# A change to a kernel

A Trainium2 kernel in Tile. Each change is traced through the code before it is run; then its result is given, and at the end why.

## The inputs

From the reference program:

~~~python
kernel_name = 'mk_xattn_seq_d4_seqx_r8_47b00c'
~~~

The reference program's inputs, by name, type and shape:

~~~text
x: float32 [16, 56, 256]
ctx_1024: float32 [16, 1500, 128]
pos_1xS: int32 [1, 56]
mask_BxS2_bk0: bool [16, 1500]
mask_BxS_ik0: int32 [16, 56]
L0_xattn_W_mem: float32 [256, 128]
L0_xattn_W_gate: float32 [256, 512]
L0_xattn_b_gate: float32 [256]
L0_xattn_norm_w: float32 [256]
L1_xattn_ln_q_g: float32 [256]
L1_xattn_ln_q_b: float32 [256]
L1_xattn_Wq: float32 [256, 1024]
L1_xattn_Wkv: float32 [128, 2048]
L1_xattn_Wo: float32 [1024, 256]
L1_xattn_attn_gate: float32 [1]
L1_xattn_ln_ff_g: float32 [256]
L1_xattn_ln_ff_b: float32 [256]
L1_xattn_W1: float32 [256, 1024]
L1_xattn_W2: float32 [1024, 256]
L1_xattn_ff_gate: float32 [1]
L2_xattn_ln_in_w: float32 [256]
L2_xattn_ln_post_attn_w: float32 [256]
L2_xattn_ln_post_cross_w: float32 [256]
L2_xattn_v_qkv: float32 [256, 768]
L2_xattn_l_qkv: float32 [256, 768]
L2_xattn_v_dense: float32 [256, 256]
L2_xattn_l_dense: float32 [256, 256]
L2_xattn_cq_w: float32 [256, 128]
L2_xattn_ckv_w: float32 [128, 256]
L2_xattn_cdense_w: float32 [128, 256]
L2_xattn_v_gate: float32 [256, 688]
L2_xattn_v_up: float32 [256, 688]
L2_xattn_v_down: float32 [688, 256]
L2_xattn_l_gate: float32 [256, 688]
L2_xattn_l_up: float32 [256, 688]
L2_xattn_l_down: float32 [688, 256]
L3_xattn_ln_q_g: float32 [256]
L3_xattn_ln_q_b: float32 [256]
L3_xattn_Wq: float32 [256, 1024]
L3_xattn_Wkv: float32 [128, 2048]
L3_xattn_Wo: float32 [1024, 256]
L3_xattn_attn_gate: float32 [1]
L3_xattn_ln_ff_g: float32 [256]
L3_xattn_ln_ff_b: float32 [256]
L3_xattn_W1: float32 [256, 1024]
L3_xattn_W2: float32 [1024, 256]
L3_xattn_ff_gate: float32 [1]
~~~

## The kernel

This version passes the check below. Parts that the changes do not touch are left out, as marked.

~~~python
from contextlib import ExitStack
from functools import partial
import concourse.bass as bass
import concourse.tile as tile
from concourse import mybir
from concourse.masks import make_identity
from concourse._compat import with_exitstack
F32 = mybir.dt.float32
F32R = mybir.dt.float32r
BF16 = mybir.dt.bfloat16
I32 = mybir.dt.int32
U32 = mybir.dt.uint32
U8 = mybir.dt.uint8
AF = mybir.ActivationFunctionType
ALU = mybir.AluOpType
AX = mybir.AxisListType
PSUM = bass.MemoryType.PSUM
B, N, M = 16, 56, 1500
D, DM = 256, 128
G = 4
NG = B // G
T = G * N
NT = G // 2
TP = 2 * N
NC, CP = 12, 125
NS, SW = 3, 500
VW = 33
KV = NC * 4 * VW + 32
H = 16
R = H * N
FFI = 1024
I2 = 688
NF2 = 6
BIG = 1.0e30
LOWEST = -3.0e38
VEC = {
# ... lines 37 to 45 left out
GATE = {"L1_attn": 0, "L1_ff": 1, "L3_attn": 2, "L3_ff": 3}
@with_exitstack
def tile_kernel(ctx: ExitStack, tc: tile.TileContext, a, layers=4, groups=NG):
    nc = tc.nc
    const = ctx.enter_context(tc.tile_pool(name="const", bufs=1))
    wpool = ctx.enter_context(tc.tile_pool(name="w", bufs=3))
    kpool = ctx.enter_context(tc.tile_pool(name="ctxp", bufs=2))
    mpool = ctx.enter_context(tc.tile_pool(name="mask", bufs=2))
    big = ctx.enter_context(tc.tile_pool(name="big", bufs=2))
    ppool = ctx.enter_context(tc.tile_pool(name="pp", bufs=6))
    ptpool = ctx.enter_context(tc.tile_pool(name="ptp", bufs=4))
    xpool = ctx.enter_context(tc.tile_pool(name="xp", bufs=2))
    tpool = ctx.enter_context(tc.tile_pool(name="tp", bufs=5))
    small = ctx.enter_context(tc.tile_pool(name="small", bufs=12))
    ps_s = ctx.enter_context(tc.tile_pool(name="ps_s", bufs=3, space=PSUM))
    ps_t = ctx.enter_context(tc.tile_pool(name="ps_t", bufs=2, space=PSUM))
    ps_o = ctx.enter_context(tc.tile_pool(name="ps_o", bufs=1, space=PSUM))
    ps_m = ctx.enter_context(tc.tile_pool(name="ps_m", bufs=2, space=PSUM))
    def psum(pool, tag):
        return pool.tile([128, 512], F32, tag=tag, name=tag)
    def mm():
        return psum(ps_m, "mm")
    def turn():
        return psum(ps_t, "t")
    def stat(w):
        return small.tile([128, w], F32, tag="stat", name="stat", padded_shape=[128, 16])
    def few(w):
        return small.tile([128, w], F32, tag="few", name="few", padded_shape=[128, 8])
    def tmp(name):
        return tpool.tile([128, 512], F32, tag="tmp", name=name)
    def load_kt(b):
        kt = kpool.tile([DM, M], F32, tag="kt", name="kt")
        nc.sync.dma_start(kt, a["ctxT"][b])
        return kt
    def load_kv(b):
        kv = kpool.tile([CP, KV], F32, tag="kv", name="kv")[:, : NC * DM].rearrange(
            "p (c d) -> p c d", c=NC
        )
        nc.sync.dma_start(kv, a["ctx"][b])
        return kv
    def load_ctx(b):
        return load_kt(b), load_kv(b)
    def load_mask(b):
        m32 = mpool.tile([128, M // 4], U32, tag="m32", bufs=1, name="m32")
        nc.sync.dma_start(m32, a["mask_k"][b : b + 1, :].to_broadcast([128, M // 4]))
        mb = mpool.tile([128, M], BF16, tag="mb", name="mb")
        nc.gpsimd.tensor_scalar(mb, m32.bitcast(U8), BIG, -BIG, ALU.mult, ALU.add)
        return mb
    def load_w(*parts, tag="w", bufs=None):
        w = wpool.tile([128, 2048], F32, tag=tag, bufs=bufs, name=tag)
        got, at = [], 0
        for src, c, f in parts:
            view = w[:, at : at + c * f].rearrange("p (c f) -> p c f", c=c)
            rows = src.shape[0]
            full = rows // 128
            nc.sync.dma_start(
                view[:, :full, :], src[: full * 128, :].rearrange("(c p) f -> p c f", p=128)
            )
            if rows % 128:
                nc.sync.dma_start(view[: rows % 128, full, :], src[full * 128 :, :])
            got.append(view)
            at += c * f
        return got
    xs = [const.tile([TP, NT, D], F32, name=f"x{gi}") for gi in range(groups)]
    def load_x(gi):
        nc.sync.dma_start(
            xs[gi], a["x"][gi * T : (gi + 1) * T, :].rearrange("(i p) d -> p i d", p=TP)
        )
    ident = const.tile([128, 128], F32, name="ident")
    make_identity(nc, ident)
    sizes = {"hm": 18, "m_pair": 2 * 64, "causal": N, "vecs": 22, "gates": 4, "rope": 33}
    tables = const.tile([128, sum(sizes.values())], F32, name="tables")
    at, views = 0, {}
# ... lines 119 to 125 left out
    l2w = const.tile([128, 768], F32, name="l2w")
    ck, cv = l2w[:, :DM], l2w[:, DM : 2 * DM]
    cd = l2w[:, 2 * DM :].rearrange("p (g d) -> p g d", g=2)
    nml = const.tile([TP, 128], F32, name="nml")
    ones = const.tile([128, 1], F32, name="ones")
    eps5 = const.tile([128, 1], F32, name="eps5")
    eps6 = const.tile([128, 1], F32, name="eps6")
    nc.vector.memset(eps5, 1e-5)
    nc.vector.memset(eps6, 1e-6)
    vm = const.tile([128, B, N], BF16, name="vm")
    nvm = const.tile([128, B, N], BF16, name="nvm")
    rope = const.tile([TP, 32], F32, name="rope")
    def fill_constants():
# ... lines 139 to 141 left out
        nc.vector.memset(nml, 0.0)
        nc.vector.memset(ones, 1.0)
        nc.vector.tensor_copy(ones.bitcast(F32R), ones)
        tt = ppool.tile([128, M], I32, tag="p", name="tt")
        nc.sync.dma_start(tt[:, : B * N], a["token_types"].to_broadcast([128, B * N]))
        is1 = ppool.tile([128, M], F32, tag="p", name="is1")
        nc.vector.tensor_scalar(is1[:, : B * N], tt[:, : B * N], 1.0, None, ALU.is_equal)
# ... lines 149 to 152 left out
        room = ppool.tile([128, M], F32, tag="p", name="room")[:N]
        posi, posf, wrap = (room[:, lo : lo + N] for lo in (0, 64, 128))
        posi = posi.bitcast(I32)
        pick = room[:, 256 : 256 + 2 * N].rearrange("p (i n) -> p i n", i=2)
        nc.sync.dma_start(posi, a["positions"].to_broadcast([N, N]))
        nc.vector.tensor_copy(posf, posi)
        nc.vector.tensor_scalar(wrap, posf, 0.0, float(N), ALU.is_lt, ALU.mult)
# ... lines 160 to 164 left out
        nc.tensor.matmul(
            rp[:TP, :32], pick.rearrange("p i n -> p (i n)"), tab[:, 0:32], start=True, stop=True
        )
        nc.vector.tensor_copy(rope, rp[:TP, :32])
    def scalar_copy(out, in_, scale=1.0):
        nc.scalar.activation(out, in_, AF.Copy, scale=scale)
    def to_T(xn):
        p = mm()
        for c in range(2):
            for i in range(NT):
                nc.tensor.transpose(
                    p[:, c * T + i * TP : c * T + (i + 1) * TP],
                    xn[:, i, c * 128 : (c + 1) * 128],
                    ident[:TP, :TP],
                )
        return p[:, : 2 * T].rearrange("p (c t) -> p c t", c=2)
    def layernorm_T(x, g, b):
# ... lines 182 to 191 left out
        xn = xpool.tile([TP, NT, D], F32, tag="xn", name="xn")
# ... lines 193 to 198 left out
        xT = xpool.tile([128, 2, T], F32, tag="xT", bufs=5, name="xT")
# ... lines 200 to 206 left out
    def rms_rstd(x):
        ss = stat(NT)[:TP]
        sq = xpool.tile([TP, NT, D], F32, tag="xn", name="sq")
        for i in range(NT):
            nc.scalar.activation(sq[:, i, :], x[:, i, :], AF.Square, accum_out=ss[:, i : i + 1])
        rstd = stat(NT)[:TP]
        nc.scalar.activation(rstd, ss, AF.Sqrt, bias=eps6[:TP], scale=1.0 / D)
        nc.vector.reciprocal(rstd, rstd)
        return rstd
    def rmsnorm_T(x, w, gi, masked):
        rstd = rms_rstd(x)
        xn = xpool.tile([TP, NT, D], F32, tag="xn", name="xn")
# ... lines 219 to 224 left out
        if not masked:
            xT = xpool.tile([128, 2, T], F32, tag="xT", bufs=5, name="xT")
# ... lines 227 to 232 left out
        for m in (vm, nvm):
            xT = xpool.tile([128, 2, T], F32, tag="xT", bufs=5, name="xT")
# ... lines 235 to 242 left out
    def attend(qa, rows, kt, kv, mask, ot):
        for g0 in range(0, rows, 256):
            gw = min(256, rows - g0)
            ps = []
            for off in range(g0, g0 + gw, 128):
                n = min(128, g0 + gw - off)
                p = ppool.tile([128, M], F32, tag="p", name="p")
                mx = few(NS)
                for s in range(NS):
                    sc = psum(ps_s, "sc")
                    cols = slice(s * SW, (s + 1) * SW)
                    nc.tensor.matmul(
                        sc[:n, :SW], qa[:, off : off + n], kt[:, cols], start=True, stop=True
                    )
                    if mask is None:
                        nc.vector.tensor_scalar(
                            p[:n, cols], sc[:n, :SW], 1.0, LOWEST, ALU.mult, ALU.max,
                            accum_out=mx[:n, s : s + 1],
                        )
                    else:
                        nc.vector.tensor_tensor_reduce(
                            p[:n, cols], sc[:n, :SW], mask[:n, cols], 1.0, LOWEST,
                            ALU.add, ALU.max, mx[:n, s : s + 1],
                        )
                nm = few(1)
                nc.vector.tensor_reduce(nm[:n], mx[:n, :NS], AX.X, ALU.max, negate=True)
                den = few(1)
                nc.scalar.activation(p[:n], p[:n], AF.Exp, bias=nm[:n], accum_out=den[:n])
                nc.vector.reciprocal(den[:n], den[:n])
                nc.vector.tensor_scalar(p[:n], p[:n], den[:n], None, ALU.mult)
                ps.append((off - g0, n, p))
            o = psum(ps_o, "o")
            step = max(s for s in (1, 2, 3, 4, 6) if s * gw <= 512)
            for c0 in range(0, NC, step):
                t = turn()
                for j in range(step):
                    c = c0 + j
                    for off, n, p in ps:
                        nc.tensor.transpose(
                            t[:CP, j * gw + off : j * gw + off + n],
                            p[:n, c * CP : (c + 1) * CP],
                            ident[:n, :n],
                        )
                pt = ptpool.tile([CP, 512], F32, tag="pt", name="pt")
                if (c0 // step) % 3 == 0:
                    nc.vector.tensor_copy(pt[:, : step * gw], t[:CP, : step * gw])
                else:
                    scalar_copy(pt[:, : step * gw], t[:CP, : step * gw])
                for j in range(step):
                    c = c0 + j
# ... lines 293 to 295 left out
                    )
            scalar_copy(ot[:, g0 : g0 + gw], o[:, :gw])
    def long_tile(name):
        return big.tile([128, 1920], F32, tag="qT", name=name)
    memory_w, halves_of, queries = [], {}, {}
    def pre0(gi):
        x = xs[gi]
        load_x(gi)
        if not gi:
            w = wpool.tile([128, 2048], F32, tag="w", name="w")
# ... lines 306 to 314 left out
        for c in range(2):
            nc.tensor.matmul(q[:, :T], w_mem[:, c, :], hT[:, c, :], start=(c == 0), stop=(c == 1))
        qT = l0[:, 3 * T : 3 * T + 64 * G].rearrange("p (b n) -> p b n", b=G)
        nc.vector.memset(qT[:, :, N:], 0.0)
        scalar_copy(qT[:, :, :N], q[:, :T].rearrange("p (b n) -> p b n", b=G), 1.0 / 16.0)
        queries[gi] = qT
        return hT, l0[:, 2 * T : 3 * T]
    def load_pair(n):
        kvs = []
        for b in (2 * n, 2 * n + 1):
            if n % 3:
                kv = big.tile([128, 2 * R], F32, tag=("ot", "hT")[n % 3 - 1], name="kv_")
                kv = kv[:CP, : NC * DM].rearrange("p (c d) -> p c d", c=NC)
                nc.sync.dma_start(kv, a["ctx"][b])
            else:
                kv = load_kv(b)
            kvs.append(kv)
        halves_of[n] = kvs
    def turn_pair(n):
        kts = [
            kpool.tile([DM, M], F32, tag="kt", name="kt"),
            big.tile([128, 2 * R], F32, tag="qa", name="kt_")[:, :M],
        ]
        kvs = halves_of[n]
        for s in range(NS):
            for i in range(2):
                t = turn()
                for j in range(4):
                    last = nc.tensor.transpose(
                        t[:, j * CP : (j + 1) * CP], kvs[i][:, 4 * s + j, :], ident[:CP, :CP]
                    )
                dst = kts[i][:, s * SW : (s + 1) * SW]
                if (i + s) % 2:
                    nc.vector.tensor_copy(dst, t[:, :SW])
                else:
                    scalar_copy(dst, t[:, :SW])
        halves_of[n] = kts, kvs, last.ins.name
    def first0(gi, state):
        if not gi:
            load_pair(1)
            w = memory_w[0]
            nc.sync.dma_start(w[:, 256:1536], a["L0_w"][:, 256:])
            nc.sync.dma_start(w[:, 1536:1792], a["b_gate"].to_broadcast([128, D]))
            nc.sync.dma_start(w[:, 1792:], a["norm_w"].to_broadcast([128, D]))
            turn_pair(0)
            scores_pair(0)
    def scores_pair(n):
        kts, kvs, turned_at = halves_of[n]
        qT = queries[n * 2 // G]
        b0 = n * 2 % G
        p = ppool.tile([128, M], F32, tag="p", name="p")
        mx = few(NS)
        for s in range(NS):
            sc = psum(ps_s, "sc")
            cols = slice(s * SW, (s + 1) * SW)
            for i in range(2):
                product = nc.tensor.matmul(
                    sc[i * 64 : (i + 1) * 64, :SW], qT[:, b0 + i, :], kts[i][:, cols],
                    start=True, stop=True,
                )
                tc.add_manual_dep(
# ... lines 376 to 378 left out
                    ),
                    reason="products in halves stand together",
                )
            nc.vector.tensor_scalar(
                p[:, cols], sc[:, :SW], 1.0, LOWEST, ALU.mult, ALU.max,
                accum_out=mx[:, s : s + 1],
            )
        nm = few(1)
        nc.vector.tensor_reduce(nm, mx[:, :NS], AX.X, ALU.max, negate=True)
        den = few(1)
        nc.scalar.activation(p, p, AF.Exp, bias=nm, accum_out=den)
        nc.vector.reciprocal(den, den)
        halves_of[n] = kvs, p, den
    def att0(gi, state, then):
        hT, cT = state
        for b0 in range(0, G, 2):
            if b0 + 2 == G:
# ... lines 396 to 402 left out
            kvs, p, den = halves_of.pop(at)
            o = psum(ps_o, "o")
            for c0 in range(0, NC, 4):
                t = turn()
                for j in range(4):
                    nc.tensor.transpose(
                        t[:CP, j * 128 : (j + 1) * 128],
                        p[:, (c0 + j) * CP : (c0 + j + 1) * CP], ident,
                    )
                pt = ptpool.tile([CP, 512], F32, tag="pt", name="pt")
                if c0 == 0:
                    nc.vector.tensor_copy(pt, t[:CP])
                else:
                    scalar_copy(pt, t[:CP])
                for j in range(4):
                    c = c0 + j
                    for i in range(2):
                        nc.tensor.matmul(
                            o[i * 64 : (i + 1) * 64, :DM],
                            pt[:, j * 128 + i * 64 : j * 128 + (i + 1) * 64], kvs[i][:, c, :],
                            start=(c == 0), stop=(c == NC - 1), skip_group_check=True,
                        )
            on = mpool.tile([128, 2, T], F32, tag="own", bufs=1, name="on").rearrange(
                "p s t -> p (s t)"
            )[:, :DM]
            nc.vector.tensor_scalar(on, o[:, :DM], den, None, ALU.mult)
            t = turn()
            nc.tensor.transpose(t[:, :128], on, ident)
            scalar_copy(
                cT[:, b0 * N : (b0 + 2) * N].rearrange("p (i n) -> p i n", i=2),
                t[:, :128].rearrange("p (i n) -> p i n", i=2)[:, :, :N],
            )
        if not gi:
            fill_constants()
    def post0(gi, state):
        x = xs[gi]
        hT, cT = state
        w = memory_w[0]
        w_memT = w[:, 256:512]
# ... lines 442 to 444 left out
        for c in range(2):
            nc.tensor.matmul(
                mp[:, c * T : (c + 1) * T], w_memT[:, c * 128 : (c + 1) * 128], cT,
                start=True, stop=True,
            )
        mT = xpool.tile([128, 2, T], F32, tag="xT", bufs=5, name="mT")
        scalar_copy(mT, mp[:, : 2 * T].rearrange("p (c t) -> p c t", c=2))
        gp = mm()
        for i in range(NT):
            for f in range(4):
                src = hT if f < 2 else mT
                nc.tensor.matmul(
                    gp[:TP, i * D : (i + 1) * D], src[:, f % 2, i * TP : (i + 1) * TP],
                    w_gateT[:, f, :], start=(f == 0), stop=(f == 3),
                )
        gate = xpool.tile([TP, NT, D], F32, tag="xn", name="gate")
# ... lines 461 to 464 left out
        for i in range(NT):
            nc.tensor.matmul(
                np_[:TP, i * D : (i + 1) * D], cT[:, i * TP : (i + 1) * TP], w_memT,
                start=True, stop=True,
            )
        nc.vector.tensor_mul(
            gate, np_[:TP, : NT * D].rearrange("p (i d) -> p i d", i=NT), gate
        )
        nc.vector.tensor_add(x, x, gate)
        rstd = rms_rstd(x)
        for i in range(NT):
            nc.vector.scalar_tensor_tensor(
                x[:, i, :], x[:, i, :], rstd[:, i : i + 1], nw_b, ALU.mult, ALU.mult
            )
    heads_w = {}
    def pre13(name, gi):
        x = xs[gi]
        (wq,) = load_w((a[name + "_Wq"], 2, H * 64))
        xT = layernorm_T(x, name + "_ln_q_g", name + "_ln_q_b")
        qT = long_tile("qT")[:, : 8 * T].rearrange("p (j t) -> p j t", j=8)
        for j0 in range(0, 8, 2):
            p = mm()
            for j in range(2):
                for c in range(2):
                    nc.tensor.matmul(
                        p[:, j * T : (j + 1) * T],
                        wq[:, c, (j0 + j) * 128 : (j0 + j + 1) * 128], xT[:, c, :],
                        start=(c == 0), stop=(c == 1),
                    )
            scalar_copy(
                qT[:, j0 : j0 + 2, :], p[:, : 2 * T].rearrange("p (j t) -> p j t", j=2), 0.125
            )
        return {"qT": qT}
    def absorbed(name, qT, pr):
        wkT = heads_w[name][0]
        tok = slice(pr * TP, (pr + 1) * TP)
        qa = big.tile([128, 2, H, N], F32, tag="qa", name="qa")
        for j0 in range(0, 8, 4):
            halves = [turn() for _ in range(2)]
            for j in range(4):
                for e in range(2):
                    nc.tensor.matmul(
                        halves[e][:, j * TP : (j + 1) * TP],
                        wkT[e * 64 : (e + 1) * 64, j0 + j, :],
                        qT[e * 64 : (e + 1) * 64, j0 + j, tok],
                        start=True, stop=True,
                    )
            for e in range(2):
                for b in range(2):
                    src = halves[e][:, : 4 * TP].rearrange("p (j b n) -> p b j n", b=2, n=N)[:, b]
                    dst = qa[:, b].rearrange("p (j e) n -> p e j n", e=2)[:, e, j0 : j0 + 4]
                    if b:
                        nc.vector.tensor_copy(dst, src)
                    else:
                        scalar_copy(dst, src)
        return qa
    def att13(name, gi, state, then):
        qT = state["qT"]
        wv = heads_w[name][1][:, 0, :]
        oT = big.tile([128, 8, T], F32, tag="hT", bufs=2, name="oT")
        qa = state["qa"]
        for pr in range(NT):
            tok = slice(pr * TP, (pr + 1) * TP)
            ot = big.tile([128, 2, H, N], F32, tag="ot", name="ot")
            for b in range(2):
                bi = gi * G + pr * 2 + b
                if b:
                    if pr + 1 < NT:
                        after = absorbed(name, qT, pr + 1)
                    else:
                        then()
                attend(
                    qa[:, b].rearrange("p h n -> p (h n)"), R, *load_ctx(bi), load_mask(bi),
                    ot[:, b].rearrange("p h n -> p (h n)"),
                )
            for j0 in range(0, 8, 4):
                p = turn()
                for j in range(4):
                    for e in range(2):
                        h = 2 * (j0 + j) + e
                        nc.tensor.matmul(
                            p[e * 64 : (e + 1) * 64, j * TP : (j + 1) * TP],
                            wv[:, h * 64 : (h + 1) * 64], ot[:, :, h, :],
                            start=True, stop=True,
                        )
                scalar_copy(
                    oT[:, j0 : j0 + 4, tok], p[:, : 4 * TP].rearrange("p (j t) -> p j t", j=4)
                )
            qa = after
        state["oT"] = oT
    def first13(name, gi, state):
        if name not in heads_w:
            heads_w[name] = load_w(
                (a[name + "_WkT"], 8, DM), (a[name + "_Wv"], 1, H * 64), tag="wl", bufs=1
            )
        state["qa"] = absorbed(name, state["qT"], 0)
    def post13(name, gi, state):
        x = xs[gi]
        oT = state["oT"]
        gc = GATE[name + "_attn"]
        (wo,) = load_w((a[name + "_Wo"], 8, D))
        p = mm()
        for i in range(NT):
            for j in range(8):
                nc.tensor.matmul(
                    p[:TP, i * D : (i + 1) * D], oT[:, j, i * TP : (i + 1) * TP], wo[:, j, :],
                    start=(j == 0), stop=(j == 7),
                )
        xf = x.rearrange("p i d -> p (i d)")
        nc.vector.scalar_tensor_tensor(
            xf, p[:TP, : NT * D], gates[:TP, gc : gc + 1], xf, ALU.mult, ALU.add
        )
        (w1,) = load_w((a[name + "_W1"], 2, FFI))
        xT = layernorm_T(x, name + "_ln_ff_g", name + "_ln_ff_b")
        hT = big.tile([128, 8, T], F32, tag="hT", bufs=2, name="hT")
        for j0 in range(0, 8, 2):
            p = mm()
            for j in range(2):
                for c in range(2):
                    nc.tensor.matmul(
                        p[:, j * T : (j + 1) * T],
                        w1[:, c, (j0 + j) * 128 : (j0 + j + 1) * 128], xT[:, c, :],
                        start=(c == 0), stop=(c == 1),
                    )
            nc.scalar.activation(
                hT[:, j0 : j0 + 2, :], p[:, : 2 * T].rearrange("p (j t) -> p j t", j=2), AF.Gelu
            )
        (w2,) = load_w((a[name + "_W2"], 8, D))
        p = mm()
        for i in range(NT):
            for j in range(8):
                nc.tensor.matmul(
                    p[:TP, i * D : (i + 1) * D], hT[:, j, i * TP : (i + 1) * TP], w2[:, j, :],
                    start=(j == 0), stop=(j == 7),
                )
        nc.vector.scalar_tensor_tensor(
            xf, p[:TP, : NT * D], gates[:TP, gc + 1 : gc + 2], xf, ALU.mult, ALU.add
        )
    def self_attention(qT, kT, vb, b, cT):
        tok = slice(b * N, (b + 1) * N)
        sp = mm()
        for c in range(2):
            qblk = tmp("qblk")[:, : 8 * N].rearrange("p (h n) -> p h n", h=8)
            nc.vector.tensor_tensor(
                qblk, qT[:, c, tok].unsqueeze(1).to_broadcast([128, 8, N]),
                m_self.unsqueeze(2).to_broadcast([128, 8, N]), ALU.mult,
            )
            for j in range(4):
                at = (c * 4 + j) * N
                nc.tensor.matmul(
                    sp[:TP, at : at + N],
                    qblk[:, 2 * j : 2 * j + 2, :].rearrange("p h n -> p (h n)"),
                    kT[:, c, tok], start=True, stop=True,
                )
        s = tmp("s")[:TP, : 8 * N].rearrange("p (j k) -> p j k", j=8)
        nc.vector.tensor_tensor(
            s, sp[:TP, : 8 * N].rearrange("p (j k) -> p j k", j=8),
            causal.unsqueeze(1).to_broadcast([TP, 8, N]), ALU.add,
        )
        mx = stat(8)[:TP]
        nc.vector.tensor_reduce(mx, s, AX.X, ALU.max)
        nc.vector.tensor_tensor(s, s, mx.unsqueeze(2).to_broadcast([TP, 8, N]), ALU.subtract)
        nc.scalar.activation(s, s, AF.Exp)
        den = stat(8)[:TP]
        nc.vector.tensor_reduce(den, s, AX.X, ALU.add)
        nc.vector.reciprocal(den, den)
        nc.vector.tensor_tensor(s, s, den.unsqueeze(2).to_broadcast([TP, 8, N]), ALU.mult)
        for c in range(2):
            t = mm()
# ... lines 634 to 640 left out
            for j in range(4):
                nc.tensor.matmul(
                    o[j * 32 : (j + 1) * 32, :TP],
                    vb[:, c * 128 + j * 32 : c * 128 + (j + 1) * 32],
                    pt[:, j * TP : (j + 1) * TP], start=True, stop=True,
                )
            own = tmp("own")[:, :TP].rearrange("p (h n) -> p h n", h=2)
            nc.vector.tensor_tensor(
                own, o[:, :TP].rearrange("p (h n) -> p h n", h=2),
                m_two.unsqueeze(2).to_broadcast([128, 2, N]), ALU.mult,
            )
            nc.vector.tensor_add(cT[:, c, tok], own[:, 0], own[:, 1])
    def pre2(gi):
# ... lines 654 to 657 left out
        (cqw,) = load_w((a["L2_cq_w4"], 2, 4 * DM))
        xe = rmsnorm_T(x, "L2_ln_in_w", gi, True)
        experts = [(xe[0], wqv, 0), (xe[0], wqv, 1), (xe[1], wql, 0), (xe[1], wql, 1)]
        l2 = long_tile("l2")
        qkT = l2[:, : 4 * T].rearrange("p (c t) -> p c t", c=4)
        for i in range(NT):
# ... lines 664 to 673 left out
            def tabl(lo, hi):
                return rope[:, lo:hi].unsqueeze(1).to_broadcast([TP, 32, hi - lo])
            nc.vector.tensor_tensor(qk, pv, tabl(0, 16), ALU.mult)
            nc.vector.tensor_tensor(qr[:, :, 0:8], pv[:, :, 8:16], tabl(16, 24), ALU.mult)
# ... lines 678 to 699 left out
        cT = xpool.tile([128, 2, T], F32, tag="xT", bufs=5, name="cT")
# ... lines 701 to 703 left out
        for n, m in enumerate((vm, nvm)):
            mrow = m[:, gi * G : (gi + 1) * G, :].rearrange("p b n -> p (b n)")
            nc.vector.tensor_tensor(
                ce[:, n], cT, mrow.unsqueeze(1).to_broadcast([128, 2, T]), ALU.mult
            )
        p = mm()
        for i in range(NT):
            for n in range(2):
                for c in range(2):
                    nc.tensor.matmul(
                        p[:TP, i * D : (i + 1) * D], ce[:, n, c, i * TP : (i + 1) * TP],
                        (vd, ld)[n][:, c, :], start=(n + c == 0), stop=(n + c == 2),
                    )
        nc.vector.tensor_add(xf, xf, p[:TP, : NT * D])
        xT = rmsnorm_T(x, "L2_ln_post_cross_w", gi, False)
        cq = l2[:, 4 * T : 8 * T].rearrange("p (g t) -> p g t", g=4)
        for g0 in range(0, 4, 2):
            p = mm()
            for g in range(2):
                for c in range(2):
                    nc.tensor.matmul(
                        p[:, g * T : (g + 1) * T], cqw[:, c, (g0 + g) * DM : (g0 + g + 1) * DM],
                        xT[:, c, :], start=(c == 0), stop=(c == 1),
                    )
            pv = p[:, : 2 * T].rearrange("p (g t) -> p g t", g=2)
            dst = cq[:, g0 : g0 + 2, :]
            scalar_copy(dst.bitcast(F32R), pv, 8.0 ** -0.5)
            nc.vector.scalar_tensor_tensor(
                dst[64:].bitcast(F32R), pv[64:], 8.0 ** -0.5, dst[64:], ALU.mult, ALU.subtract
            )
        return {"cq": cq, "ccT": l2[:, : 2 * T].rearrange("p (g t) -> p g t", g=2)}
    cross = {}
    def keys_values(b, state):
        made = {}
        state["made"][b % G] = made
        kt = load_kt(b)
        kh, kl = (big.tile([128, 2 * R], F32, tag="qa", name=n)[:, :M] for n in ("kh", "kl"))
        made["k"] = kh, kl
        vc = kpool.tile([CP, KV], F32, tag="kv", name="vc")
        made["v"] = vc
        vcs = vc[:, : NC * 4 * VW].rearrange("p (c g d) -> p c g d", c=NC, g=4)
        nc.gpsimd.memset(vcs[:, :, :, 32:33], 1.0)
        nc.gpsimd.memset(vc[:, NC * 4 * VW :], 0.0)
        qs = mpool.tile([128, 4, 4, N], F32, tag="mb", name="qs")
        made["q"] = qs
        cq = state["cq"][:, :, b % G * N : (b % G + 1) * N]
        nc.gpsimd.tensor_tensor(
            qs.bitcast(F32R), cq.unsqueeze(2).to_broadcast([128, 4, 4, N]),
            m_four.unsqueeze(1).unsqueeze(3).to_broadcast([128, 4, 4, N]), ALU.mult,
        )
        for s in range(NS):
            p = turn()
            cols = slice(s * SW, (s + 1) * SW)
            nc.tensor.matmul(p[:, :SW], ck, kt[:, cols], start=True, stop=True)
            scalar_copy(kh[:, cols].bitcast(F32R), p[:, :SW])
            nc.vector.tensor_tensor(
                kl[:, cols].bitcast(F32R), p[:, :SW], kh[:, cols], ALU.subtract
            )
            yield
        for c0 in range(0, NC, 4):
            p = turn()
            for c in range(c0, c0 + 4):
                nc.tensor.matmul(
                    p[:CP, (c - c0) * DM : (c - c0 + 1) * DM], kt[:, c * CP : (c + 1) * CP],
                    cv, start=True, stop=True,
                )
            scalar_copy(
                vcs[:, c0 : c0 + 4, :, 0:32],
                p[:CP, : 4 * DM].rearrange("p (c g d) -> p c g d", c=4, g=4),
            )
            yield
    def made_of(n):
        gi, at = divmod(n, 2 * G)
        return cross[gi]["made"][at // 2]
    def ask(n):
        made = made_of(n)
        k4s = made.setdefault("k4", {})
        for g in (n % 2 * 2, n % 2 * 2 + 1):
            k4s[g] = ppool.tile([128, M], F32, tag="p", name="k4")
            for i in range(4):
                nc.sync.dma_start(
                    k4s[g][i * 32 : (i + 1) * 32], made["k"][i % 2][g * 32 : (g + 1) * 32]
                )
    def maxima(n):
        made = made_of(n)
        mx = small.tile([TP, 4, NS], F32, tag="mx", bufs=2, name="mx")
        for k in range(4):
            g, e = n % 2 * 2 + k // 2, k % 2
            q = made["q"][:, g, 2 * e : 2 * e + 2, :].rearrange("p h n -> p (h n)").bitcast(F32R)
            for s in range(NS):
                cols = slice(s * SW, (s + 1) * SW)
                sc = psum(ps_s, "sc")
                nc.tensor.matmul(
                    sc[:TP, :SW], q, made["k4"][g][:, cols].bitcast(F32R), start=True, stop=True
                )
                nc.vector.tensor_scalar(
                    sc[:TP, :SW], sc[:TP, :SW], 1.0, LOWEST, ALU.mult, ALU.max,
                    accum_out=mx[:, k, s : s + 1],
                )
                yield
        nm = few(4)[:TP]
        nc.vector.tensor_reduce(nm, mx, AX.X, ALU.max, negate=True)
        nc.vector.tensor_copy(nml[:, 0:4].bitcast(F32R), nm)
        nc.vector.tensor_tensor(nml[:, 4:8].bitcast(F32R), nm, nml[:, 0:4], ALU.subtract)
        t = turn()
        nc.tensor.transpose(t[:, :TP], nml, ident[:TP, :TP])
        if "room" not in made:
            made["room"] = big.tile([128, 2 * R], F32, tag="ot", name="cross")
        sh = made["room"][:, n % 2 * 4 * TP : (n % 2 + 1) * 4 * TP].rearrange(
            "p (k q) -> p k q", k=4
        )
        nc.vector.tensor_tensor(
            sh.bitcast(F32R), t[:, :TP].unsqueeze(1).to_broadcast([128, 4, TP]),
            m_block.unsqueeze(2).to_broadcast([128, 4, TP]), ALU.mult,
        )
        made.setdefault("sh", {})[n % 2] = sh
        yield
    def weights(n, r):
        made = made_of(n)
        sh = made["sh"][n % 2]
        pts = []
        for i in range(2):
            g = n % 2 * 2 + i
            q = made["q"][:, g].rearrange("p h n -> p (h n)").bitcast(F32R)
            t = turn()
            nc.tensor.matmul(
                t[:CP, : 2 * T].rearrange("p (j q) -> p j q", j=2),
                ones.bitcast(F32R).to_broadcast([128, CP]),
                sh[:, 2 * i : 2 * i + 2].rearrange("p e q -> p (e q)").unsqueeze(1)
                .to_broadcast([128, 2, T]).bitcast(F32R),
                start=True, stop=False, skip_group_check=True,
            )
            for j in range(2):
                c = 2 * r + j
                nc.tensor.matmul(
                    t[:CP, j * T : (j + 1) * T],
                    made["k4"][g][:, c * CP : (c + 1) * CP].bitcast(F32R), q,
                    start=False, stop=True, skip_group_check=True,
                )
            pt = ptpool.tile([CP, 512], F32, tag="pt", name="pt")
            nc.scalar.activation(pt[:, : 2 * T], t[:CP, : 2 * T], AF.Exp)
            pts.append(pt)
        return pts
    def sums(n, r, pts, o, last):
        made = made_of(n)
        half = n % 2
        for j in range(2):
            c = 2 * r + j
            for i in range(2):
                at = (c * 4 + 2 * half + i) * VW
                av = nc.tensor.matmul(
                    o[i * 64 : (i + 1) * 64, half * T : (half + 1) * T],
                    made["v"][:, at : at + 64], pts[i][:, j * T : (j + 1) * T],
                    start=(c == 0), stop=(c == NC - 1), skip_group_check=True,
                )
                if c == 0 and half:
                    tc.add_manual_dep(
                        av.ins, last[i],
                        mybir.DependencyInfo(
                            mybir.DependencyClass.NoSync, mybir.DependencyReason.DATA
                        ),
                        reason="groups of sums in a bank",
                    )
                last[i] = av.ins.name
    def cross_own(o, out):
        own = mpool.tile([128, 2 * T], F32, tag="own", bufs=1, name="own")
        scalar_copy(own, o[:, : 2 * T])
        t = turn()
        for k in range(4):
            nc.tensor.transpose(
                t[:TP, k * 128 : (k + 1) * 128], own[:, k * TP : (k + 1) * TP], ident
            )
        rden = few(8)[:TP].rearrange("p (g e i) -> p g e i", g=2, e=2)
        nc.vector.reciprocal(
            rden, t[:TP].rearrange("p (g e i d) -> p g e i d", g=2, e=2, i=2)[:, :, :, :, 32]
        )
        rd = ptpool.tile([CP, 512], F32, tag="pt", name="rd")[:TP].rearrange(
            "p (g e i d) -> p g e i d", g=2, e=2, i=2
        )
        for e in range(2):
            nc.vector.tensor_tensor(
                rd[:, :, e], m_pair[:, e].unsqueeze(1).unsqueeze(1).to_broadcast([TP, 2, 2, 64]),
                rden[:, :, e].unsqueeze(3).to_broadcast([TP, 2, 2, 64]), ALU.mult,
            )
        r = turn()
        for k in range(4):
            nc.tensor.transpose(
                r[:, k * TP : (k + 1) * TP],
                rd[:, k // 2, k % 2].rearrange("p i d -> p (i d)"), ident[:TP, :TP],
            )
        nc.vector.tensor_tensor(own, own, r[:, : 2 * T], ALU.mult)
        ownv = own.rearrange("p (g e q) -> p g e q", g=2, e=2)
        nc.vector.tensor_add(ownv[:, :, 0], ownv[:, :, 0], ownv[:, :, 1])
        nc.vector.tensor_add(out, ownv[:, :, 0, :N], ownv[:, :, 0, N:])
    def first2(gi, state):
        cross[gi] = state
        state["made"] = {}
        for _ in keys_values(gi * G, state):
            pass
    def att2(gi, state, then):
        x = xs[gi]
        xf = x.rearrange("p i d -> p (i d)")
        ccT = state["ccT"]
        start, end = gi * 2 * G, groups * 2 * G
        if not gi:
            ask(0)
            ask(1)
            for _ in maxima(0):
                pass
        ready = cross.pop("ready", None)
        for n in range(start, start + 2 * G):
            b, half = divmod(n - start, 2)
            if not half:
                o = psum(ps_o, "o")
                last = [None, None]
                making = keys_values(gi * G + b + 1, state) if b + 1 < G else iter(())
                if b + 1 == G:
                    then()
            looking = maxima(n + 1) if n + 1 < end else iter(())
            if ready is None:
                ready = weights(n, 0)
            for r in range(NC // 2):
                pts = ready
                if r == NC // 2 - 1:
                    for _ in looking:
                        pass
                    ready = weights(n + 1, 0) if n + 1 < end else None
                else:
                    ready = weights(n, r + 1)
                if not half:
                    next(making, None)
                if r == 3 and n + 2 < end:
                    ask(n + 2)
                for _ in range(3):
                    next(looking, None)
                sums(n, r, pts, o, last)
            if half:
                cross_own(o, ccT[:, :, b * N : (b + 1) * N])
        cross["ready"] = ready
        p = turn()
        for i in range(NT):
            for g in range(2):
                nc.tensor.matmul(
                    p[:TP, i * D : (i + 1) * D], ccT[:, g, i * TP : (i + 1) * TP], cd[:, g, :],
                    start=(g == 0), stop=(g == 1),
                )
        nc.vector.tensor_add(xf, xf, p[:TP, : NT * D])
    def post2(gi, state):
        x = xs[gi]
        xf = x.rearrange("p i d -> p (i d)")
        xe = rmsnorm_T(x, "L2_ln_post_attn_w", gi, True)
        hs, downs = [], []
        for n, e in enumerate("vl"):
            (wg,) = load_w((a[f"L2_{e}_gate"], 2, I2))
            (wu,) = load_w((a[f"L2_{e}_up"], 2, I2))
            hT = big.tile([128, 8, T], F32, tag="hT", bufs=2, name="h2T")
            for f in range(NF2):
                cols = slice(f * 128, min(I2, (f + 1) * 128))
                w = cols.stop - cols.start
                p = mm()
                for k, wt in enumerate((wg, wu)):
                    for c in range(2):
                        nc.tensor.matmul(
                            p[:w, k * T : (k + 1) * T], wt[:, c, cols], xe[n][:, c, :],
                            start=(c == 0), stop=(c == 1),
                        )
                nc.scalar.activation(hT[:w, f, :], p[:w, :T], AF.Silu)
                nc.vector.tensor_tensor(hT[:w, f, :], p[:w, T : 2 * T], hT[:w, f, :], ALU.mult)
# ... lines 972 to 985 left out
    for name in ("L1", "L3"):
        parts.append(tuple(partial(f, name) for f in (pre13, first13, att13, post13)))
    parts.insert(2, (pre2, first2, att2, post2))
    items = [(*parts[l], gi) for l in range(layers) for gi in range(groups)]
    states = {0: items[0][0](items[0][4])}
    def first(k):
        if k < len(items):
            items[k][1](items[k][4], states[k])
    first(0)
    for k in range(len(items) + 1):
# ... lines 996 to 1004 left out
        if k < len(items):
            _, _, att, _, gi = items[k]
            att(gi, states[k], partial(first, k + 1))
def constants():
    import numpy as np
# ... lines 1010 to 1026 left out
def layout(i):
# ... lines 1028 to 1030 left out
    out = {
        "x": i["x"].reshape(B * N, D),
        "ctx": c.reshape(B, NC, CP, DM).transpose(0, 2, 1, 3),
        "ctxT": c.transpose(0, 2, 1),
        "mask_k": np.ascontiguousarray(i["mask_BxS2_bk0"]).view(np.uint32),
# ... lines 1036 to 1075 left out
def kernel(**inputs):
    import concourse.bacc as _bacc
    import concourse.tile as _tile
    from concourse.bass_utils import run_bass_kernel_spmd as _run
    nc = _bacc.Bacc("TRN2", target_bir_lowering=False, num_devices=1)
    arrays, args = {}, {}
    for name, v in layout(inputs).items():
        arrays[f"in_{name}"] = v
        args[name] = nc.dram_tensor(
            f"in_{name}", v.shape, mybir.dt.from_np(v.dtype), kind="ExternalInput"
        ).ap()
    args["out"] = nc.dram_tensor("out_x", (B * N, D), F32, kind="ExternalOutput").ap()
# ... lines 1088 to 1092 left out
~~~

## The check

Each version is built for the chip and then run in the instruction-level simulator with its race detector on. The run must end, and the outputs must be finite and agree with the reference within bounds. A version can fail by a data race, a semaphore race, a deadlock, NaN or inf, wrong values, a read of memory that it has not written, or a refusal by the build. The simulator fills memory that was never written with NaN and refuses most reads of bytes that still belong to an earlier tile. Tile gives a tile its slot at its first write; tiles of one tag take their slots in the order in which the code first writes them, while other ready work may be reordered; a deadlock over slots is found when the kernel is built. The race detector takes semaphore waits and drains, with what follows from them, as order. Queue order serves between TensorE's matmuls and transposes, except in the row-tile case below; on another engine it does not order a compute instruction's write after an earlier compute instruction's read, whatever the distance. It also counts as data races, when nothing orders them, two engines on one PSUM bank and 32-partition quadrant, reads included; two matmuls from different row tiles of one tiling mode into one bank and quadrant; and two Pool instructions in which different Q7 cores both read or both write the same 16 partitions, the cores being counted from each operand's start partition. A wait on an engine's compute instruction covers its earlier compute instructions. Most reads of SBUF or PSUM bytes last written under another tensor's name are refused, padding included.

## Change 1, to the kernel above

~~~diff
--- before.py
+++ after.py
@@ -495,12 +495,12 @@
                 qT[:, j0 : j0 + 2, :], p[:, : 2 * T].rearrange("p (j t) -> p j t", j=2), 0.125
             )
         return {"qT": qT}
-    def absorbed(name, qT, pr):
+    def absorbed(name, qT, pr, bank=turn):
         wkT = heads_w[name][0]
         tok = slice(pr * TP, (pr + 1) * TP)
         qa = big.tile([128, 2, H, N], F32, tag="qa", name="qa")
         for j0 in range(0, 8, 4):
-            halves = [turn() for _ in range(2)]
+            halves = [bank() for _ in range(2)]
             for j in range(4):
                 for e in range(2):
                     nc.tensor.matmul(
@@ -557,7 +557,7 @@
             heads_w[name] = load_w(
                 (a[name + "_WkT"], 8, DM), (a[name + "_Wv"], 1, H * 64), tag="wl", bufs=1
             )
-        state["qa"] = absorbed(name, state["qT"], 0)
+        state["qa"] = absorbed(name, state["qT"], 0, lambda: psum(ps_s, "sc"))
     def post13(name, gi, state):
         x = xs[gi]
         oT = state["oT"]
@@ -732,7 +732,7 @@
                 dst[64:].bitcast(F32R), pv[64:], 8.0 ** -0.5, dst[64:], ALU.mult, ALU.subtract
             )
         return {"cq": cq, "ccT": l2[:, : 2 * T].rearrange("p (g t) -> p g t", g=2)}
-    cross = {}
+    cross = {"begun": 0}
     def keys_values(b, state):
         made = {}
         state["made"][b % G] = made
@@ -752,7 +752,7 @@
             m_four.unsqueeze(1).unsqueeze(3).to_broadcast([128, 4, 4, N]), ALU.mult,
         )
         for s in range(NS):
-            p = turn()
+            p = psum(ps_s, "sc")
             cols = slice(s * SW, (s + 1) * SW)
             nc.tensor.matmul(p[:, :SW], ck, kt[:, cols], start=True, stop=True)
             scalar_copy(kh[:, cols].bitcast(F32R), p[:, :SW])
@@ -761,7 +761,7 @@
             )
             yield
         for c0 in range(0, NC, 4):
-            p = turn()
+            p = psum(ps_s, "sc")
             for c in range(c0, c0 + 4):
                 nc.tensor.matmul(
                     p[:CP, (c - c0) * DM : (c - c0 + 1) * DM], kt[:, c * CP : (c + 1) * CP],
@@ -805,7 +805,7 @@
         nc.vector.tensor_reduce(nm, mx, AX.X, ALU.max, negate=True)
         nc.vector.tensor_copy(nml[:, 0:4].bitcast(F32R), nm)
         nc.vector.tensor_tensor(nml[:, 4:8].bitcast(F32R), nm, nml[:, 0:4], ALU.subtract)
-        t = turn()
+        t = psum(ps_s, "sc")
         nc.tensor.transpose(t[:, :TP], nml, ident[:TP, :TP])
         if "room" not in made:
             made["room"] = big.tile([128, 2 * R], F32, tag="ot", name="cross")
@@ -817,6 +817,14 @@
             m_block.unsqueeze(2).to_broadcast([128, 4, TP]), ALU.mult,
         )
         made.setdefault("sh", {})[n % 2] = sh
+        less = made["room"][:CP, (2 + n % 2) * 4 * TP : (3 + n % 2) * 4 * TP]
+        t = psum(ps_s, "sc")
+        nc.tensor.matmul(
+            t[:CP, : 4 * TP], ones.bitcast(F32R).to_broadcast([128, CP]),
+            sh.rearrange("p k q -> p (k q)").bitcast(F32R), start=True, stop=True,
+        )
+        nc.vector.tensor_copy(less, t[:CP, : 4 * TP])
+        made.setdefault("less", {})[n % 2] = less
         yield
     def weights(n, r):
         made = made_of(n)
@@ -826,13 +834,20 @@
             g = n % 2 * 2 + i
             q = made["q"][:, g].rearrange("p h n -> p (h n)").bitcast(F32R)
             t = turn()
-            nc.tensor.matmul(
-                t[:CP, : 2 * T].rearrange("p (j q) -> p j q", j=2),
-                ones.bitcast(F32R).to_broadcast([128, CP]),
-                sh[:, 2 * i : 2 * i + 2].rearrange("p e q -> p (e q)").unsqueeze(1)
-                .to_broadcast([128, 2, T]).bitcast(F32R),
-                start=True, stop=False, skip_group_check=True,
-            )
+            both = t[:CP, : 2 * T].rearrange("p (j q) -> p j q", j=2)
+            if cross["begun"] < 2:
+                cross["begun"] += 1
+                nc.tensor.matmul(
+                    both, ones.bitcast(F32R).to_broadcast([128, CP]),
+                    sh[:, 2 * i : 2 * i + 2].rearrange("p e q -> p (e q)").unsqueeze(1)
+                    .to_broadcast([128, 2, T]).bitcast(F32R),
+                    start=True, stop=False, skip_group_check=True,
+                )
+            else:
+                scalar_copy(
+                    both, made["less"][n % 2][:, i * T : (i + 1) * T].unsqueeze(1)
+                    .to_broadcast([CP, 2, T]),
+                )
             for j in range(2):
                 c = 2 * r + j
                 nc.tensor.matmul(
@@ -868,7 +883,7 @@
     def cross_own(o, out):
         own = mpool.tile([128, 2 * T], F32, tag="own", bufs=1, name="own")
         scalar_copy(own, o[:, : 2 * T])
-        t = turn()
+        t = psum(ps_s, "sc")
         for k in range(4):
             nc.tensor.transpose(
                 t[:TP, k * 128 : (k + 1) * 128], own[:, k * TP : (k + 1) * TP], ident
@@ -885,7 +900,7 @@
                 rd[:, :, e], m_pair[:, e].unsqueeze(1).unsqueeze(1).to_broadcast([TP, 2, 2, 64]),
                 rden[:, :, e].unsqueeze(3).to_broadcast([TP, 2, 2, 64]), ALU.mult,
             )
-        r = turn()
+        r = psum(ps_s, "sc")
         for k in range(4):
             nc.tensor.transpose(
                 r[:, k * TP : (k + 1) * TP],
@@ -940,7 +955,7 @@
             if half:
                 cross_own(o, ccT[:, :, b * N : (b + 1) * N])
         cross["ready"] = ready
-        p = turn()
+        p = psum(ps_s, "sc")
         for i in range(NT):
             for g in range(2):
                 nc.tensor.matmul(
~~~

### Trace

1. The hunks in order.
- `absorbed` gains `bank=turn`, and its two `halves` come from `bank()`.
- `first13` passes `lambda: psum(ps_s, "sc")`, so group-opening `absorbed` uses tag `sc` (3 slots) and no longer `t` (2 slots).
- `cross` starts with a key `"begun"`.
- `keys_values`: three key tiles and three value tiles move from `t` to `sc`.
- `maxima`: the transpose of `nml` moves to `sc`. A new matmul into `sc` and a VectorE copy fill `less`, in `made["room"]` (tag `ot`).
- `weights`: the `ones` matmul runs for only two tiles. Later tiles get a ScalarE copy of `less` into PSUM, followed by the `start=False` matmuls.
- `cross_own`: `t` and `r` move to `sc`.
- `att2`: the last `p` moves to `sc`.

2. Size of `less`. TP=112, so 4·TP=448; R=896, so `room` has 1792 columns. `less` for half 1 spans 3·448=1344 to 4·448=1792, which ends exactly at the edge. The halves of `sh` hold 0 to 896, so nothing overlaps.

3. Who writes `less` before its first read? `maxima(n)` writes it after `sh` and before the last `yield`. `maxima(0)` is drained before `weights(0, 0)`. Later, `for _ in looking: pass` drains `maxima(n+1)` before `weights(n + 1, 0)`. For i=1 the read is columns 224 to 448, which are k=2,3, the same as `sh[:, 2:4]`. The values match the old broadcast product.

4. Do the `start=False` products add to the ScalarE values? The Trainium skill's PSUM page says ScalarE writes leave the written-bits alone, and a matmul without the first flag adds only where a bit is set. The first two `weights` tiles run with `start=True` over 448 columns and 125 rows, which round to all four quadrants, so the bits of columns 0 to 447 get set. Their first writes stand back to back on TensorE while the first tile still awaits its `Exp`, so two distinct `t` slots are expected. During L2 the printed code has no other `turn()`: `keys_values`, `maxima`, `cross_own`, `att2` and the opening `absorbed` have all left. The left-out lines of `pre2` and `post2` cannot be checked. On the printed lines the bits hold.

5. Operands of the added instructions. The `less` matmul has 448 columns, inside one bank, and reads `sh`, written as F32R. VectorE copies PSUM to SBUF, and ScalarE writes fp32 to PSUM, a 4-byte dtype. Both are legal.

6. Now slots of `sc`. Inside L2 each `sc` tile in `maxima` is consumed by one `tensor_scalar`. Those of `cross_own` depend on `o`, fed by `weights` tiles that come earlier in the code. `keys_values(b+1)` needs two `qa` slots, freed by the `ask` DMAs of the previous context: `ask(n + 2)` runs at r=3 of each n, so both asks of b precede the start of `keys_values(b+1)`. No tile there waits on a later `sc`.

7. The opening of an L1 group: in `att13` with pr=1, b=1, `then()` runs `first13` of the next group. `absorbed` takes two `sc` slots and needs one `qa` slot. Tag `qa` has two: one belongs to the current pr=1 `qa`, the other was the pr=0 one, whose attends are earlier in the code. It is free in time, the copies release both `sc` slots, and this closes.

8. The boundary from L1 to L2: at L1, gi=3, pr=1, b=1, `then()` is `first2(0, …)`, which runs all of `keys_values(0)` before
`attend(qa[:, b]…, ot[:, b]…)` for b=1. That needs two `qa` slots, for `kh` and `kl`. One is free (the pr=0 tile). The other holds `qa` of pr=1, whose half `qa[:, 1]` is read only by the score matmuls of the attend that follows. So `kh` takes the free slot and `kl` waits until those matmuls are done.

9. How does the kernel before the change get through this? There, `keys_values` holds `t` tiles: s=0 and s=1 occupy both `t` slots waiting for `kl`, and s=2 waits. The attend can still run scores in `sc`. Its 896 rows make seven chunks. Six fill the six `p` slots of tag `p`. The seventh has no `p` slot until transposes run, but its three score matmuls fit the three `sc` slots without one. All reads of `qa` are then done, its slot goes to `kl`, and the `t` tiles drain. The old version passes because scores and keys use different tags.

10. The same point after the change, by hand.
- s=0: `sc` slot 1 is written by `ck @ kt`. `kh` is copied. `kl[:, 0:500]` waits for the `qa` slot, so slot 1 keeps a pending reader.
- s=1: slot 2 is written; its subtraction also writes `kl` and waits.
- s=2: slot 3 is written and waits likewise.
- c0=0: the value tile needs a fourth `sc` slot and stalls.
- The attend for b=1 wants its first `sc` tile after that value tile, since tiles of one tag are first written in code order.

11. Could any of the three be released? Each has the reader `nc.vector.tensor_tensor(kl[:, cols]…, p[:, :SW], kh[:, cols], ALU.subtract)`, and that needs `kl` to have a slot. Could `kl` take the other slot? `kh` holds it, and its release needs the `ask` DMAs, later in the code. Could the attend's scores go ahead of the keys? Code order within tag `sc` forbids it. The cycle is: `sc` slots → `kl` → release of `qa` → score matmuls of the attend → `sc` slots. It does not depend on timing.

12. The remaining place, the L3 opening inside the last `att2`: the two asks of the last context were issued at the two preceding n, so a `qa` slot frees and this closes.

13. Weighing: the written-bit scheme and `less` hold on the printed lines, with a small doubt over left-out lines. The slot cycle of steps 8 to 11 is certain on every schedule and is met while the kernel is built, before any value is computed. The forecast is a deadlock over the `sc` and `qa` slots.

Verdict before the run: it deadlocks (chance of passing: 4 in 100).

### Result

The version deadlocked.

~~~text
DeadlockException: Deadlock detected!
Tile wl_14948 (needed by I-14949, InstDMACopy from kernel.py::101) is waiting for a slot of tag 'wl' (without tag= or offset=, a tile's tag is its name) of pool 'w' (bufs=1); all of that tag's slots are held by wl_1186.
Tile w_7827 (needed by I-7828, InstDMACopy from kernel.py::101) is waiting for a slot of tag 'w' (without tag= or offset=, a tile's tag is its name) of pool 'w' (bufs=3); all of that tag's slots are held by w_7740, w_7760, w_7807.
Tile kt_8263 (needed by I-8264, InstDMACopy from kernel.py::78) is waiting for a slot of tag 'kt' (without tag= or offset=, a tile's tag is its name) of pool 'ctxp' (bufs=2); all of that tag's slots are held by kt_7351, kt_7390.
Tile qs_8270 (needed by I-8271, InstTensorTensor from kernel.py::750) is waiting for a slot of tag 'mb' of pool 'mask' (bufs=2); all of that tag's slots are held by mb_7396, qs_7358.
Tile m32_15792 (needed by I-15793, InstDMACopy from kernel.py::90) is waiting for a slot of tag 'm32' (without tag= or offset=, a tile's tag is its name) of pool 'mask' (bufs=1); all of that tag's slots are held by m32_15433.
Tile kl_7354 (needed by I-7363, InstTensorTensor from kernel.py::759) is waiting for a slot of tag 'qa' of pool 'big' (bufs=2); all of that tag's slots are held by kh_7353, qa_6641.
Tile sc_7372 (needed by I-7373, InstMatmult from kernel.py::766) is waiting for a slot of tag 'sc' (without tag= or offset=, a tile's tag is its name) of pool 'ps_s' (bufs=3); all of that tag's slots are held by sc_7360, sc_7364, sc_7368.
Tile vc_8267 (needed by I-8268, InstMemset from kernel.py::745) is waiting for a slot of tag 'kv' of pool 'ctxp' (bufs=2); all of that tag's slots are held by kv_7392, vc_7355.
If the tiles on a line above must be live at the same time, raise bufs= for their tag or give some of them another tag.
  line 1103, in kernel: with _tile.TileContext(nc) as tc:
~~~

## Trying a fix

Step 11 found this cycle: `sc_7360`, `sc_7364` and `sc_7368` are the three key tiles, `kl_7354` waits behind `kh_7353` and `qa_6641`, and `sc_7372` is the first value tile. At context 0 the blocked key tiles need another tag than the scores.

~~~diff
--- before.py
+++ after.py
@@ -753,5 +753,5 @@
         )
         for s in range(NS):
-            p = psum(ps_s, "sc")
+            p = psum(ps_s, "sc") if b else turn()
             cols = slice(s * SW, (s + 1) * SW)
             nc.tensor.matmul(p[:, :SW], ck, kt[:, cols], start=True, stop=True)
~~~

With `b` 0 the key tiles wait in `t`. The value tiles need no `kl` and pass through `sc`, so the attend's seven score chunks finish as in step 9 and free `qa`. Context 0 is made before the first `weights` tiles, so their two `start=True` products still set the bits. Later contexts keep `sc`. The remaining risk is a fault that the deadlock hid: the two first `weights` tiles sharing one slot, or left-out `turn()` calls. Chance of passing: 77 in 100.

The patched version was refused by the build.

~~~text
DOES NOT COMPILE: [INTERNAL_ERROR] [NCC_INLA001] Unhandled exception with message: === BIR verification failed ===
Reason: Instruction output is consumed by FP32r matmult I-8236 but is not rounded to FP32r
Instruction: I-8237
Opcode: TensorCopy
Instruction Source: (TensorCopy: I-8237)Source Kernel "kernel:"File "kernel.py",line 826
Output index: 0
Argument AP:
Access Pattern: [[1792,125],[1,448]]
Offset: 896
Memory Location: {cross_8233}@SB<0,117216>(128x7168)#Internal DebugInfo: <cross_8233||[128, 1792]>
[cut]
~~~

### A second try, on top of the first

The first fault is gone: the build now gets past the slots, and a refusal that the deadlock hid shows. `I-8237` is the `TensorCopy` into `less`: offset 896, 125 partitions and 448 columns are half 0 of `less` in `made["room"]` (`cross_8233`). The likely reader `I-8236` is the `ones` matmul just before it, which takes `sh` from that location as F32R. Columns 0 to 447 and 896 to 1343 do not overlap, so the verifier evidently goes by the location. Step 5 missed that. The message is cut after the location. While it stays in `made["room"]`, `less` must be written as F32R. That rounds the sum of the two parts of `nml`, whereas the first two tiles take it unrounded from `ones`, so those tiles need the rounded `less` too: one query needs one shift.

~~~diff
--- before.py
+++ after.py
@@ -824,5 +824,5 @@
             sh.rearrange("p k q -> p (k q)").bitcast(F32R), start=True, stop=True,
         )
-        nc.vector.tensor_copy(less, t[:CP, : 4 * TP])
+        nc.vector.tensor_copy(less.bitcast(F32R), t[:CP, : 4 * TP])
         made.setdefault("less", {})[n % 2] = less
         yield
@@ -842,11 +842,10 @@
                     sh[:, 2 * i : 2 * i + 2].rearrange("p e q -> p (e q)").unsqueeze(1)
                     .to_broadcast([128, 2, T]).bitcast(F32R),
-                    start=True, stop=False, skip_group_check=True,
-                )
-            else:
-                scalar_copy(
-                    both, made["less"][n % 2][:, i * T : (i + 1) * T].unsqueeze(1)
-                    .to_broadcast([CP, 2, T]),
-                )
+                    start=True, stop=True, skip_group_check=True,
+                )
+            scalar_copy(
+                both, made["less"][n % 2][:, i * T : (i + 1) * T].unsqueeze(1)
+                .to_broadcast([CP, 2, T]),
+            )
             for j in range(2):
                 c = 2 * r + j
~~~

Every printed write into `made["room"]` is then rounded to F32R. The first two tiles set the written-bits by `ones`, and the ScalarE copy then replaces their data without touching the bits. All twelve chunks of a query share one shift, which cancels in the division by the sums. No space or slot is added. Left are the distinct slots of the first two tiles and any left-out `turn()` in L2, which only the values would show. Chance of passing: 77 in 100.

The patched version passed the check.

The run passed, so the slot cycle is cured, the build accepts `less`, and the values lie within bounds; nothing was run on a chip. Given up: context 0's three key tiles return to `t`, the shift is rounded, and the first two `weights` tiles get a ScalarE copy besides `ones`. That copy and `stop=True` were not tested apart from the rounding. Which slots the first two tiles took is not shown.

## Why change 1 failed

The first rule is in the check's text: tiles of one tag are first written in code order, and a deadlock over slots is found when the kernel is built. Before the change, the keys and the attend's scores stood in different tags. At context 0 the patched version separates them again.

The second rule is in the refusal: a compute instruction's output, a memset apart, that an FP32r matmul consumes must be written rounded to FP32r. The refusal named a write to columns that the matmul just before it does not read, so the rule evidently goes by the whole tile. It does not refuse every plain write: `ones` is first filled by `nc.vector.memset(ones, 1.0)` and then rewritten through `ones.bitcast(F32R)`, and the build accepts that. `less` was an fp32 copy into `made["room"]`, beside `sh`, which the change's own `ones` matmul reads as F32R. Before the change the printed code wrote that tile through `sh.bitcast(F32R)` alone. A rounded shift does no harm to a softmax as long as all chunks of a query use the same one.

On a chip. The build stops while the instructions are being ordered, so no program exists and nothing reaches a chip.

The trace in hindsight. The forecast of a deadlock was right, and by the real cause; steps 8 to 11 decided it.

Step 5 called the added instructions legal, and the second run refuted it: once the slots were cured, the build refused the copy into `less`. The step checked that `sh` was written as F32R but not that `less` shares its tile. So step 13's "the written-bit scheme and `less` hold on the printed lines" was too generous.

Step 6 is false in "each `sc` tile in `maxima` is consumed by one `tensor_scalar`": of 14 tiles per call, 12 score tiles are; the transpose of `nml` is read by a `tensor_tensor`, the `less` product by a `tensor_copy`. The finding does not rest on it.

Step 4's "stand back to back" is false of the code: the two products into the first tile stand between the two `ones` matmuls. Its doubt about the left-out lines of `pre2` and `post2` came to nothing in the patched version, whose values agree with the reference; whether the first two tiles took distinct slots is still not shown. Step 12 is wrong to call the L3 opening "the remaining place": the first L1 group is opened through the `then` given to `att0` (the call itself stands in left-out lines), with `absorbed` in `sc`, and the trace does not examine it. The patched version passes with that opening unchanged.

To carry over. When a change moves tiles to another tag, check every place where they are issued ahead of work that uses that tag: if their readers await a slot which only that later work frees, count whether the tiles fill the tag first. When it puts new data into a tile that an F32R matmul reads, check that the new write is rounded too.
